# A change to a kernel

A Trainium2 kernel in raw Bass for eight cores. Each change is traced through the code before it is run; then its result is given, and at the end why.

## The inputs

From the reference program:

~~~python
kernel_name = 'mk_seq_postln_d1_jaxref_4096_0b775b'
def setup_inputs(seed: int = 0):
    np.random.seed(seed)
    _w = jnp.asarray
    def _L0_attn_setup():
        import math
        import jax, jax.numpy as jnp
        import numpy as np
        NH, NKV, HD, THETA = (32, 8, 128, 500000.0)
        def rotate_half(x):
            x1, x2 = jnp.split(x, 2, axis=-1)
            return jnp.concatenate((-x2, x1), axis=-1)
        def rope_cos_sin(seq_len, dim, base, dtype):
            inv_freq = 1.0 / base ** (jnp.arange(0, dim, 2, dtype=jnp.float32) / dim)
            t = jnp.arange(seq_len, dtype=jnp.float32)
            freqs = jnp.outer(t, inv_freq)
            emb = jnp.concatenate((freqs, freqs), -1)
            return (jnp.cos(emb).astype(dtype), jnp.sin(emb).astype(dtype))
        def attention(x, wq, wk, wv, wo):
            B, S, H = x.shape
            n_rep = NH // NKV
            q = (x @ wq.T).reshape(B, S, NH, HD).transpose(0, 2, 1, 3)
            k = (x @ wk.T).reshape(B, S, NKV, HD).transpose(0, 2, 1, 3)
            v = (x @ wv.T).reshape(B, S, NKV, HD).transpose(0, 2, 1, 3)
            cos, sin = rope_cos_sin(S, HD, THETA, x.dtype)
            cos = cos[None, None]
            sin = sin[None, None]
            q = q * cos + rotate_half(q) * sin
            k = k * cos + rotate_half(k) * sin
            k = jnp.repeat(k, n_rep, axis=1)
            v = jnp.repeat(v, n_rep, axis=1)
            scores = jnp.einsum('bhqd,bhkd->bhqk', q, k) / math.sqrt(HD)
            causal = jnp.tril(jnp.ones((S, S), dtype=bool))
            scores = jnp.where(causal, scores, jnp.finfo(scores.dtype).min)
            probs = jax.nn.softmax(scores, axis=-1)
            out = jnp.einsum('bhqk,bhkd->bhqd', probs, v)
            out = out.transpose(0, 2, 1, 3).reshape(B, S, H)
            return out @ wo.T
        key = jax.random.key(seed)
        ks = jax.random.split(key, 5)
        B, S, H = (1, 2048, 4096)
        sc = 1.0 / math.sqrt(H)
        return {'x': jax.random.normal(ks[0], (B, S, H), jnp.float32), 'wq': jax.random.normal(ks[1], (H, H), jnp.float32) * sc, 'wk': jax.random.normal(ks[2], (NKV * HD, H), jnp.float32) * sc, 'wv': jax.random.normal(ks[3], (NKV * HD, H), jnp.float32) * sc, 'wo': jax.random.normal(ks[4], (H, H), jnp.float32) * sc}
    _L0_attn_in = _L0_attn_setup()
    def _L0_ffn_setup():
        import jax, jax.numpy as jnp
        import numpy as np
        key = jax.random.key(seed)
        k1, k2 = jax.random.split(key)
        B, S, D_IN, D_OUT = (4, 2048, 4096, 4096)
        input = jax.random.normal(k1, (B, S, D_IN), dtype=jnp.float32)
        bound = 1.0 / np.sqrt(D_IN)
        weight = jax.random.uniform(k2, (D_OUT, D_IN), dtype=jnp.float32, minval=-bound, maxval=bound)
        scale_param = jnp.ones((D_OUT,), dtype=jnp.float32)
        return {'input': input, 'weight': weight, 'scale_param': scale_param}
    _L0_ffn_in = _L0_ffn_setup()
    _d = {
        "L0_attn_x": _L0_attn_in["x"],
        "L0_attn_wq": _L0_attn_in["wq"],
        "L0_attn_wk": _L0_attn_in["wk"],
        "L0_attn_wv": _L0_attn_in["wv"],
        "L0_attn_wo": _L0_attn_in["wo"],
        "L0_ffn_weight": _L0_ffn_in["weight"],
        "L0_ffn_scale_param": _L0_ffn_in["scale_param"],
    }
    _x0 = _d["L0_attn_x"]
    _d["L0_attn_x"] = jax.random.normal(jax.random.fold_in(jax.random.key(seed), 1), (8, 2048, 4096), dtype=_x0.dtype)
    del _x0
    return _d
~~~

## The kernel

This version passes the check below. Parts that the changes do not touch are left out, as marked.

~~~python
import math
from contextlib import ExitStack
import numpy as np
import concourse.bass as bass
import concourse.mybir as mybir
from concourse.bass_utils import run_bass_kernel_spmd
F32 = mybir.dt.float32
BF16 = mybir.dt.bfloat16
FP8 = mybir.dt.float8e4
AF = mybir.ActivationFunctionType
ALU = mybir.AluOpType
AX = mybir.AxisListType
S, D = 2048, 4096
NH, NKV, HD = 32, 8, 128
GQ = NH // NKV
IC = D // 128
ISCALE = 1.0 / math.sqrt(HD)
NG = NH * 4
PAIRS0 = (0, 2, 6, 12)
N_PAIR = NH * 20
N_QT = 6
N_TILE = 288
def pair_of(p):
    h, i = divmod(p, 20)
    qc = max(q for q in range(4) if PAIRS0[q] <= i)
    return h, qc, 2 * (i - PAIRS0[qc])
def select_no(p):
    h, qc, j0 = pair_of(p)
    return 2 * (h * 4 + qc) + (j0 - 4 * qc) // 2 if j0 >= 4 * qc else None
def last_pair(gi):
    return (gi // 4) * 20 + PAIRS0[gi % 4] + 2 * (gi % 4) + 1
def first_pair(gi):
    return (gi // 4) * 20 + PAIRS0[gi % 4]
TILES = [(k, 0, c) for p in (0, 2) for k in "kvq" for c in (p, p + 1)]
SLOT_TILES = [()]
# ... lines 36 to 42 left out
N_PROJ = len(TILES)
ROPE_NO, VT_NO = {}, {}
# ... lines 45 to 49 left out
ROPE_Q = {(_x[1], _x[2]): ROPE_NO[_t] for _t, _x in enumerate(TILES) if _x[0] == "q"}
ROPE_K = {(_x[1], _x[2]): ROPE_NO[_t] for _t, _x in enumerate(TILES) if _x[0] == "k"}
STRIPS = [("k", 0), ("v", 0), ("q", 0)] + [TILES[t][:2] for t in range(12, N_PROJ, 4)]
def schedule():
    signed = 0
    steps, later = [("start", 0, 0, 32), ("start", 1, 0, 12), ("turn", 0), ("start", 1, 12, 32)], []
    tick, scored = 0, []
    later.append((4, ("turn", 1)))
    def flush():
        for x in sorted([x for x in later if x[0] <= tick], key=lambda x: x[0]):
            later.remove(x)
            steps.append(x[1])
            if x[1][0] == "den":
                later.append((tick + 1, ("norm", x[1][1])))
    def product():
        p = scored.pop(0)
        steps.append(("product", p))
        h, qc, j = pair_of(p)
        if j == 4 * qc + 2:
            later.append((tick + 1, ("out", h * 4 + qc)))
            later.append((tick + 2, ("den", h * 4 + qc)))
    for s in range(1, NH + 1):
        if s < NH:
            pieces = [("piece", t, q) for t in SLOT_TILES[s] for q in range(4)]
        else:
            pieces = [("early", u, c, min(c + 4, 30)) for c in range(0, 30, 4) for u in range(2)]
        pairs = range((s - 1) * 20, s * 20)
        n = max(len(pieces), len(pairs))
        i0 = 6 if s == 1 else 0
        for i in range(n):
            for p in pairs[max(i - i0, 0) * len(pairs) // (n - i0):max(i + 1 - i0, 0) * len(pairs) // (n - i0)]:
                steps.append(("score", p))
                if pair_of(p)[2] >= 4 * pair_of(p)[1]:
                    steps.append(("select", p))
                if p:
                    steps.append(("acc", p - 1))
                if len(scored) == 2:
                    product()
                scored.append(p)
            for x in pieces[i * len(pieces) // n:(i + 1) * len(pieces) // n]:
                steps.append(x)
                if x[0] == "piece" and x[2] == 3 and TILES[x[1]][0] == "v" and VT_NO[x[1]] % 2:
                    later.append((tick + 2, ("turn", VT_NO[x[1]] // 2)))
            j, i1 = divmod(i, 15)
            if j < (len(pieces) // 32 * 2 or s in (4, 8, 12, 16)):
                if i1 in (2, 9):
                    steps.append(("abs", signed + j, i1 // 9))
                elif i1 in (4, 11):
                    steps.append(("sign", signed + j, i1 // 11))
                elif i1 == 13:
                    steps.append(("scale", signed + j))
            tick += 1
            flush()
        signed += len(pieces) // 32 * 2 or s in (4, 8, 12, 16)
    steps.append(("acc", N_PAIR - 1))
    while scored:
        tick += 1
        product()
    while later:
        tick += 1
        flush()
    return steps
STEPS = schedule()
RING = {x: i for i, x in enumerate(x for x in STEPS if x[0] in ("score", "den", "turn", "scale"))}
N_RING = len(RING)
LATE = ([("w", k, w) for w in range(32) for k in (0, 1)] + [("w", k, w) for w in range(32) for k in (2, 3)]
        + [("f", k, w) for w in range(32) for k in (0, 1)] + [("f", k, w) for k in (2, 3, 4) for w in range(32)])
def tokens(stage, k):
    return (k * 512, 512) if stage == "w" or k < 3 else (768 + k * 256, 256)
TILE_NO = {x: u for u, x in enumerate(LATE)}
LATE_STRIPS = [(u, u + 1) for u in range(0, 192, 2)] + [(u, u) for u in range(192, N_TILE)]
STRIP_OF = {u: n for n, (a, b) in enumerate(LATE_STRIPS) for u in (a, b)}
NORMS = [("w", 0), ("w", 1), ("w", 2), ("w", 3), ("f", 0), ("f", 1), ("f", 2), ("f", 3), ("f", 4)]
LAST_OF = [TILE_NO[a, k, 31] for a, k in NORMS]
SUMS_AT = [x + 2 if i < 6 else x + 1 for i, x in enumerate(LAST_OF)]
def norm_items():
    queue, out = [], []
    for u in range(N_TILE):
        n = 1 if u < 192 and u % 8 or 224 <= u < 256 else 2
        out.append(queue[:n] if len(queue) else [])
        queue = queue[n:]
        for m, at in enumerate(SUMS_AT):
            if at == u:
                queue += [(m, w) for w in range(32)]
    queue += [(8, w) for w in range(32)]
    return out + [queue]
ITEMS = norm_items()
ITEM_NO = {x: i for i, x in enumerate(x for y in ITEMS for x in y)}
def build_nc():
    nc = bass.Bass("TRN2", target_bir_lowering=False, dynamic_dma_scratch_size=8192)
    dt = nc.dram_tensor
    i_xt = dt("xt", [IC, 128, S], F32, kind="ExternalInput").ap()
    i_wq = dt("wq_s", [NH, 128, D], F32, kind="ExternalInput").ap()
    i_wk = dt("wk_s", [NKV, 128, D], F32, kind="ExternalInput").ap()
    i_wv = dt("wv_s", [NKV, 128, D], F32, kind="ExternalInput").ap()
    i_wo = dt("wo_s", [IC, 128, D], F32, kind="ExternalInput").ap()
    i_wf = dt("wf_s", [IC, 128, D], F32, kind="ExternalInput").ap()
    i_sp = dt("sp", [128, IC], F32, kind="ExternalInput").ap()
    i_cos = dt("ropecos", [128, S], F32, kind="ExternalInput").ap()
    i_sin2 = dt("ropesin2", [128, S], F32, kind="ExternalInput").ap()
    i_eye = dt("eye128", [128, 128], F32, kind="ExternalInput").ap()
    o_out = dt("out", [IC, 128, S], F32, kind="ExternalOutput").ap()
    d_at = dt("attn_scr", [NH, 128, S], BF16, kind="Internal").ap()
    d_sg = dt("sgn_scr", [IC, 128, D], FP8, kind="Internal").ap()
    d_wo = dt("wo_scr", [IC, 128, D], BF16, kind="Internal").ap()
    d_xa = dt("xa_scr", [IC, 128, S], F32, kind="Internal").ap()
# ... lines 156 to 159 left out
    def sem(name):
        return en(nc.semaphore(name))
    def sems(name, n):
        return [en(nc.semaphore(f"{name}{j}")) for j in range(n)]
    l_const, l_rope, l_sp = sem("l_const"), sem("l_rope"), sem("l_sp")
    l_x, l_s0 = sems("l_x", 2 * IC), sems("l_s0_", 8)
    l_ws, l_wf, l_sgst, l_att = sems("l_ws", 2), sem("l_wf"), sem("l_sgst"), sems("l_att", 2)
    l_wo, l_wl, l_sg, l_out = sem("l_wo"), sems("l_wl", 3), sems("l_sg", 4), sem("l_out")
    l_ah, l_xn, l_xast = sems("l_ah", 10), sems("l_xn", 3), sems("l_xast", 3)
    l_xl, l_nst = sems("l_xl", 3), sems("l_nst", 3)
    g_sel, v_one, t_proj, v_mul, v_rope, a_vt = sem("g_sel"), sem("v_one"), sem("t_proj"), sem("v_mul"), sem("v_rope"), sem("a_vt")
    t_ring, a_ring, a_rcp = sem("t_ring"), sem("a_ring"), sem("a_rcp")
    t_pv, a_pv = sem("t_pv"), sem("a_pv")
    v_sum, v_acc, v_accb, g_att = sem("v_sum"), sem("v_acc"), sem("v_accb"), sem("g_att")
    v_abs, a_sgn, v_cs = sem("v_abs"), sem("a_sgn"), sem("v_cs")
    t_late, v_tf, v_xa, a_sq = sem("t_late"), sem("v_tf"), sem("v_xa"), sem("a_sq")
# ... lines 176 to 178 left out
    XT = sx.enter_context(nc.sbuf_tensor("xtb", [128, IC * S], BF16))
    WS = [sx.enter_context(nc.sbuf_tensor(f"ws{j}", [128, D], BF16)) for j in range(2)]
    sx.close()
    YF = en(nc.sbuf_tensor("yfb", [128, IC * 512], F32))
    en(nc.sbuf_tensor("yfpad", [128, IC * 512], F32))
    W8 = [en(nc.sbuf_tensor(f"sgb{j}", [128, D], FP8)) for j in range(4)]
    EYEB = en(nc.sbuf_tensor("eyeb", [128, 128], BF16))
    ONE128 = en(nc.sbuf_tensor("one128", [128, 128], BF16))
    ONE32 = en(nc.sbuf_tensor("one32", [128, 128], F32))
    CSC = en(nc.sbuf_tensor("csc", [128, IC], F32))
    SPC = en(nc.sbuf_tensor("spc", [128, IC], F32))
    sa = ExitStack()
    ea = sa.enter_context
    COS = ea(nc.sbuf_tensor("cosb", [128, S], F32))
    SIN2 = ea(nc.sbuf_tensor("sin2b", [128, S], F32))
    s0 = ExitStack()
    FIRST = [s0.enter_context(nc.sbuf_tensor(f"first{j}", [128, D], BF16)) for j in range(2)]
    s0.close()
    WF = ea(nc.sbuf_tensor("wf", [128, D // 2], BF16))
    SG = ea(nc.sbuf_tensor("sg", [128, D // 2], FP8))
    PB = [ea(nc.sbuf_tensor(f"pb{j}", [128, 1024], BF16)) for j in range(3)]
    PVS = [ea(nc.sbuf_tensor(f"pvs{j}", [128, 512], F32)) for j in range(2)]
    KT = [ea(nc.sbuf_tensor(f"kt{j}", [128, S], BF16)) for j in range(2)]
    VB = [ea(nc.sbuf_tensor(f"vb{j}", [128, S], BF16)) for j in range(2)]
    QT = [ea(nc.sbuf_tensor(f"qt{j}", [128, 512], BF16)) for j in range(N_QT)]
    ACC = ea(nc.sbuf_tensor("acc", [128, 512], F32))
    ACCB = [ea(nc.sbuf_tensor(f"accb{j}", [128, 512], BF16)) for j in range(2)]
    RDB = [ea(nc.sbuf_tensor(f"rdb{j}", [128, 512], F32)) for j in range(2)]
    ATTN = [ea(nc.sbuf_tensor(f"attn{j}", [128, 512], BF16)) for j in range(2)]
    TMP1 = ea(nc.sbuf_tensor("tmp1", [128, 512], F32))
    VTS = [ea(nc.sbuf_tensor(f"vts{j}", [128, 512], BF16)) for j in range(2)]
    ABSP = ea(nc.sbuf_tensor("absp", [128, 256], F32))
    sa.close()
    sl = ExitStack()
    el = sl.enter_context
    WS.append(el(nc.sbuf_tensor("ws2", [128, D], BF16)))
    XN = [el(nc.sbuf_tensor(f"xn{j}", [128, 512], F32)) for j in range(3)]
    XA = [el(nc.sbuf_tensor(f"xa{j}", [128, 512], F32)) for j in range(3)]
    SQ = [el(nc.sbuf_tensor(f"sq{j}", [128, 512], F32)) for j in range(2)]
    TF = [el(nc.sbuf_tensor(f"tf{j}", [128, 512], F32)) for j in range(2)]
    XL = [el(nc.sbuf_tensor(f"xl{j}", [128, 512], F32)) for j in range(3)]
    NY = [el(nc.sbuf_tensor(f"ny{j}", [128, 512], F32)) for j in range(3)]
    ACS = [el(nc.sbuf_tensor(f"acs{j}", [128, 512], F32)) for j in range(2)]
    ACQ = [el(nc.sbuf_tensor(f"acq{j}", [128, 512], F32)) for j in range(2)]
    MEAN = [el(nc.sbuf_tensor(f"mean{j}", [128, 512], F32)) for j in range(2)]
    RSTD = [el(nc.sbuf_tensor(f"rstd{j}", [128, 512], F32)) for j in range(2)]
    MSQ = el(nc.sbuf_tensor("msq", [128, 512], F32))
    YX = el(nc.sbuf_tensor("yx", [128, 4 * 512], F32))
    sl.close()
    HALF = [XT[:, p * IC * 1024:(p + 1) * IC * 1024] for p in range(2)]
    def rows(k, c, stage="w"):
        t0, nt = tokens(stage, k)
        c0 = c * 1024 + t0 % 1024
        return HALF[t0 // 1024][:, c0:c0 + nt]
    PJ = [en(nc.psum_tensor(f"pj{j}", [128, 512], F32)) for j in range(2)]
    SR = [en(nc.psum_tensor(f"sr{j}", [128, 1024], F32)) for j in range(2)]
    PV = [en(nc.psum_tensor(f"pv{j}", [128, 512], F32)) for j in range(2)]
    LATE_BANKS = [PJ[0][:], PJ[1][:], SR[0][:, 0:512], SR[0][:, 512:1024], SR[1][:, 0:512], SR[1][:, 512:1024]]
    START_BANKS = [SR[0][:, 0:512], SR[0][:, 512:1024], PJ[0][:], PJ[1][:], SR[1][:, 0:512], SR[1][:, 512:1024],
                   PV[0][:], PV[1][:], PJ[0][:], PJ[1][:], SR[0][:, 0:512], SR[0][:, 512:1024]]
    def proj_bank(t):
        return START_BANKS[t] if t < 12 else PJ[t % 2][:]
    def ring_bank(e):
        return SR[e % 2 if e else 1]
    def proj_evacuated(eng, t):
        if t in VT_NO:
            eng.wait_ge(a_vt, VT_NO[t] + 1)
        else:
            eng.wait_ge(v_rope, ROPE_NO[t] + 1)
    def strip(n):
        return WS[n % 3] if n < 64 else W8[(n + 2) % 4]
    def strip_landed(eng, n):
        if n < 64:
            eng.wait_ge(l_wl[n % 3], 16 * (n // 3 + 1))
        else:
            eng.wait_ge(l_sg[n % 4], 16 * (n // 4 - 15))
    def width(u):
        return tokens(*LATE[u][:2])[1]
    def sum_of(u):
        stage, k, w = LATE[u]
        if u < 192:
            return XA[u % 3][:]
        if k == 2:
            return YF[:, w * 512:w * 512 + 512]
        if k == 4:
            return YF[:, 6144 + w * 256:6400 + w * 256]
        return YX[:, w * 256:w * 256 + 256] if w < 8 else YF[:, (w - 8) * 256:(w - 7) * 256]
    def tile_stored(eng, u):
        eng.wait_ge(l_xast[u % 3], 16 * (u // 3 + 1))
    def item_stored(eng, n):
        eng.wait_ge(l_nst[n % 3], 16 * (n // 3 + 1))
    def exponentials_ready(eng, p):
        if select_no(p) is None:
            eng.wait_ge(a_ring, RING["score", p] + 1)
        else:
            eng.wait_ge(g_sel, select_no(p) + 1)
    def tensor_program(t):
        t.wait_ge(v_one, 2)
        t.wait_ge(l_const, 16)
        def start(p, c0, c1):
            for c in range(c0, c1):
                if p == 0 and c % 4 == 0:
                    t.wait_ge(l_s0[c // 4], 48)
                t.wait_ge(l_x[p * IC + c], 16)
                for i in range(6):
                    tile = p * 6 + i
# ... lines 285 to 289 left out
                    if c == IC - 1:
                        mm.then_inc(t_proj, 1)
        def piece(tile, q):
            n, ch = tile // 4, TILES[tile][2]
            if q == 0:
                t.wait_ge(l_ws[n % 2], 16 * ((n - 1) // 2))
                proj_evacuated(t, tile - 2 if tile >= 14 else tile - 4)
            for c in range(q * 8, q * 8 + 8):
                mm = t.matmul(proj_bank(tile), WS[n % 2][:, c * 128:(c + 1) * 128], rows(ch, c),
                              start=(c == 0), stop=(c == IC - 1))
            if q == 3:
                mm.then_inc(t_proj, 1)
        def ring_free(e):
            if e == 0:
                t.wait_ge(v_rope, 4)
            elif e == 1:
                t.wait_ge(a_ring, 1)
            elif e == 2:
                t.wait_ge(v_rope, 8)
            else:
                t.wait_ge(a_ring, e - 1)
        def score(p):
            h, qc, j0 = pair_of(p)
            e = RING["score", p]
# ... lines 314 to 317 left out
            for j in (j0, j0 + 1):
                c0 = max(0, j - 4 * qc) * 128
                po = (j % 2) * 512
                mm = t.matmul(ring_bank(e)[:, po + c0:po + 512], kt[:, j * 128:(j + 1) * 128],
                              QT[gi % N_QT][:, c0:512], start=True, stop=True)
            mm.then_inc(t_ring, 1)
        def product(p):
            h, qc, j0 = pair_of(p)
            gi, vb = h * 4 + qc, VB[(h // GQ) % 2]
            exponentials_ready(t, p)
            if j0 == 0:
                t.wait_ge(a_ring, RING["turn", (h // GQ) * 2 + qc // 2] + 1)
                if gi >= 2:
                    t.wait_ge(a_pv, gi - 1)
                else:
                    t.wait_ge(v_rope, 5 + gi)
            for j in (j0, j0 + 1):
                c0 = max(0, j - 4 * qc) * 128
                po = (j % 2) * 512
                mm = t.matmul(PV[gi % 2][:, c0:512], vb[:, j * 128:(j + 1) * 128], PB[p % 3][:, po + c0:po + 512],
                              start=(j == 0), stop=(j == 4 * qc + 3))
            if j0 == 4 * qc + 2:
                mm.then_inc(t_pv, 1)
        def den(gi):
            e = RING["den", gi]
            ring_free(e)
            t.wait_ge(v_accb, gi + 1)
            t.matmul(ring_bank(e)[:, 0:512], ONE128[:], ACCB[gi % 2][:], start=True, stop=True).then_inc(t_ring, 1)
        def turn(k):
            e = RING["turn", k]
            ring_free(e)
            t.wait_ge(a_vt, 2 * k + 2)
            for b in range(8):
                mm = t.matmul(ring_bank(e)[:, b * 128:(b + 1) * 128], VTS[b // 4][:, b % 4 * 128:b % 4 * 128 + 128],
                              EYEB[:], start=True, stop=True)
            mm.then_inc(t_ring, 1)
        def scale(w):
            e = RING["scale", w]
            ring_free(e)
            t.wait_ge(v_abs, 2 * w + 2)
            t.matmul(ring_bank(e)[:, 0:1], ABSP[:, 0:128], ONE32[:, 0:1], start=True, stop=False)
            t.matmul(ring_bank(e)[:, 0:1], ABSP[:, 128:256], ONE32[:, 0:1], start=False,
                     stop=True).then_inc(t_ring, 1)
        def late(u, c0, c1):
            stage, k, w = LATE[u]
            n = STRIP_OF[u]
            if c0 == 0:
                strip_landed(t, n)
                if u < 2:
                    proj_evacuated(t, N_PROJ - 2 + u)
                elif u < 6:
                    t.wait_ge(a_ring, N_RING)
                elif u < 134:
                    t.wait_ge(v_xa, u - 5)
                else:
                    t.wait_ge(v_tf, u - 5 - 128)
                if stage == "f" and w == 0:
                    t.wait_ge(a_y1, ITEM_NO[min(k, 3), 31] + 1)
            for c in range(c0, c1):
                if stage == "w" and w == 0:
                    if c % 8 == 0:
                        t.wait_ge(l_ah[k // 2 * 5 + c // 8], 16)
                    elif c == 30:
                        t.wait_ge(l_ah[k // 2 * 5 + 4], 16)
                    elif c == 31:
                        t.wait_ge(g_att, NG - 3 + k)
                mm = t.matmul(LATE_BANKS[u % 6][:, 0:width(u)], strip(n)[:, c * 128:(c + 1) * 128], rows(k, c, stage),
                              start=(c == 0), stop=(c == IC - 1))
            if c1 == IC:
                mm.then_inc(t_late, 1)
        def sums(m):
            k = NORMS[m][1] % 2
            t.wait_ge(v_acs, LAST_OF[m] + 1)
            t.wait_ge(v_acq, LAST_OF[m] + 1)
            if m == 0:
                t.wait_ge(a_pv, NG)
            else:
                t.wait_ge(v_mv, 4 * m)
            n = tokens(*NORMS[m])[1]
            t.matmul(PV[0][:, 0:n], ONE32[:], ACS[k][:, 0:n], start=True, stop=True)
            t.matmul(PV[1][:, 0:n], ONE32[:], ACQ[k][:, 0:n], start=True, stop=True).then_inc(t_stat, 1)
        for x in STEPS:
            if x[0] == "start":
# ... lines 401 to 405 left out
            elif x[0] == "product":
                product(x[1])
            elif x[0] == "den":
                den(x[1])
            elif x[0] == "turn":
                turn(x[1])
            elif x[0] == "scale":
                scale(x[1])
            elif x[0] == "early":
                late(*x[1:])
        for u in range(N_TILE):
            late(u, 30 if u < 2 else 0, IC)
            for m in range(9):
                if SUMS_AT[m] == u:
                    sums(m)
        sums(8)
    def vector_program(v):
        v.memset(ONE128[:], 1.0).then_inc(v_one, 1)
        v.memset(ONE32[:], 1.0).then_inc(v_one, 1)
        v.wait_ge(l_rope, 32)
        def rope(tile):
# ... lines 427 to 430 left out
            else:
                dst = QT[(i * 4 + ch) % N_QT][:]
            v.wait_ge(t_proj, tile + 1)
            if r >= 1:
                v.wait_ge(v_rope, r)
# ... lines 436 to 440 left out
            if kind == "k" and i >= 2:
                v.wait_ge(t_ring, RING["score", last_pair((4 * i - 5) * 4 + 3)] + 1)
            if kind == "q" and i * 4 + ch >= N_QT:
                v.wait_ge(t_ring, RING["score", last_pair(i * 4 + ch - N_QT)] + 1)
            v.tensor_add(dst, TMP1[:], psum).then_inc(v_rope, 1)
        n_sum = 0
        def accumulate(p):
            nonlocal n_sum
            h, qc, j0 = pair_of(p)
            gi, pb = h * 4 + qc, PB[p % 3]
            c0, c1 = max(0, j0 - 4 * qc) * 128, max(0, j0 + 1 - 4 * qc) * 128
            exponentials_ready(v, p)
            if n_sum:
                v.wait_ge(v_sum, n_sum)
            if gi >= 1 and j0 == 0:
                v.wait_ge(v_accb, gi)
            if j0 == 0 and qc > 0:
                v.tensor_add(ACC[:], pb[:, 0:512], pb[:, 512:1024]).then_inc(v_acc, 1)
            else:
                if j0 == 0:
                    v.tensor_copy(ACC[:], pb[:, 0:512]).then_inc(v_sum, 1)
                else:
                    v.wait_ge(v_acc, p)
                    v.tensor_add(ACC[:, c0:512], ACC[:, c0:512], pb[:, c0:512]).then_inc(v_sum, 1)
                n_sum += 1
                v.wait_ge(v_sum, n_sum)
                v.tensor_add(ACC[:, c1:512], ACC[:, c1:512], pb[:, 512 + c1:1024]).then_inc(v_acc, 1)
            if j0 == 4 * qc + 2:
                v.wait_ge(v_acc, p + 1)
                if gi >= 2:
                    v.wait_ge(t_ring, RING["den", gi - 2] + 1)
                v.tensor_copy(ACCB[gi % 2][:], ACC[:]).then_inc(v_accb, 1)
        def absolute(w, half):
            v.wait_ge(l_wf, 16 * (2 * w + half + 1))
            if w >= 1:
                v.wait_ge(t_ring, RING["scale", w - 1] + 1)
            v.tensor_reduce(ABSP[:, half * 128:(half + 1) * 128], WF[:].rearrange("p (c o) -> p o c", c=16),
                            AX.X, ALU.add, apply_absolute_value=True).then_inc(v_abs, 1)
        for x in STEPS:
            if x[0] == "start" and x[3] == IC:
                for tile in (0, 1, 4, 5):
                    rope(x[1] * 6 + tile)
            elif x[0] == "piece" and x[2] == 3 and x[1] in ROPE_NO:
                rope(x[1])
            elif x[0] == "acc":
                accumulate(x[1])
            elif x[0] == "abs":
                absolute(x[1], x[2])
        v.wait_ge(a_ring, N_RING)
        v.wait_ge(l_sp, 16)
        v.tensor_scalar(CSC[:], CSC[:], 1.0 / D, 1e-8, op0=ALU.mult, op1=ALU.max).then_inc(v_cs, 1)
        v.wait_ge(v_cs, 1)
        v.tensor_tensor(CSC[:], CSC[:], SPC[:], op=ALU.mult).then_inc(v_cs, 1)
        v.wait_ge(v_cs, 2)
        v.wait_ge(g_att, NG)
        for j in range(2):
            v.wait_ge(l_att[j], 16 * (NG - 4) // 2)
        v.wait_ge(a_rcp, NG)
        v.wait_ge(l_sgst, 32 * IC)
        def evacuate(u):
            stage, k, w = LATE[u]
            nt = width(u)
            v.wait_ge(t_late, u + 1)
            if stage == "f":
                if u >= 130:
                    v.wait_ge(v_xa, u - 1)
                v.tensor_scalar(TF[u % 2][:, 0:nt], LATE_BANKS[u % 6][:, 0:nt], CSC[:, w:w + 1], 1.0e6,
                                op0=ALU.mult, op1=ALU.min).then_inc(v_tf, 1)
            v.wait_ge(l_xn[u % 3], 16 * (u // 3 + 1))
            if 3 <= u < 192:
                tile_stored(v, u - 3)
                v.wait_ge(a_sq, u - 2)
                v.wait_ge(v_acs, u - 2)
            if (stage, k) == ("f", 3) and w >= 8:
                v.wait_ge(v_ny, ITEM_NO[6, (w - 8) // 2] + 1)
            if (stage, k) == ("f", 4):
                v.wait_ge(v_ny, ITEM_NO[6, 12 + w // 2] + 1)
            if stage == "f":
                v.wait_ge(v_tf, u + 1 - 128)
                v.scalar_tensor_tensor(sum_of(u), TF[u % 2][:, 0:nt], -1.0e6, XN[u % 3][:, 0:nt],
                                       op0=ALU.max, op1=ALU.add).then_inc(v_xa, 1)
            else:
                v.tensor_add(XA[u % 3][:], LATE_BANKS[u % 6], XN[u % 3][:]).then_inc(v_xa, 1)
        def norm_before(u):
            stage, k, w = LATE[u]
            i = NORMS.index((stage, k))
            return i - 2 if w == 0 and i >= 2 else None
# ... lines 528 to 547 left out
        def moments(m):
# ... lines 549 to 554 left out
            v.tensor_scalar_mul(mean, PV[0][:, 0:nt], 1.0 / D).then_inc(v_mv, 1)
            v.tensor_scalar(rstd, PV[1][:, 0:nt], 1.0 / D, 1.0e-5, op0=ALU.mult, op1=ALU.add).then_inc(v_mv, 1)
            v.wait_ge(v_mv, 4 * m + 2)
            v.tensor_tensor(MSQ[:, 0:nt], mean, mean, op=ALU.mult).then_inc(v_mv, 1)
# ... lines 559 to 603 left out
    def scalar_program(s):
        def value_tile(tile):
            k = VT_NO[tile]
            s.wait_ge(t_proj, tile + 1)
            if k >= 2:
                s.wait_ge(t_ring, RING["turn", k // 2 - 1] + 1)
            s.copy(VTS[k % 2][:], proj_bank(tile)).then_inc(a_vt, 1)
        def exponential(p):
            h, qc, j0 = pair_of(p)
            e = RING["score", p]
            ps, pb = ring_bank(e), PB[p % 3]
            s.wait_ge(t_ring, e + 1)
            if p >= 3:
                s.wait_ge(v_acc, p - 2)
            if j0 >= 4 * qc:
                c0, c1 = (j0 - 4 * qc) * 128, (j0 + 1 - 4 * qc) * 128
                s.activation(pb[:, c0:512], ps[:, c0:512], AF.Exp, scale=ISCALE)
                s.activation(pb[:, 512 + c1:1024], ps[:, 512 + c1:1024], AF.Exp,
                             scale=ISCALE).then_inc(a_ring, 1)
            else:
                s.activation(pb[:], ps[:], AF.Exp, scale=ISCALE).then_inc(a_ring, 1)
        def output(gi):
            s.wait_ge(t_pv, gi + 1)
            if gi >= 2:
                s.wait_ge(g_att, gi - 1)
            s.copy(PVS[gi % 2][:], PV[gi % 2][:]).then_inc(a_pv, 1)
        def reciprocal(gi):
            e = RING["den", gi]
            s.wait_ge(t_ring, e + 1)
            if gi >= 2:
                s.wait_ge(g_att, gi - 1)
            s.activation(RDB[gi % 2][:], ring_bank(e)[:, 0:512], AF.Ln).then_inc(a_ring, 1)
            s.wait_ge(a_ring, e + 1)
            s.activation(RDB[gi % 2][:], RDB[gi % 2][:], AF.Exp, scale=-1.0).then_inc(a_rcp, 1)
        def turned(k):
            e, g, c0 = RING["turn", k], k // 2, k % 2 * 1024
            s.wait_ge(t_ring, e + 1)
            s.copy(VB[g % 2][:, c0:c0 + 1024], ring_bank(e)[:]).then_inc(a_ring, 1)
        def sign(w, half):
            n = 2 * w + half
            s.wait_ge(v_abs, n + 1)
            if n >= 1:
                s.wait_ge(l_sgst, 16 * n)
            s.activation(SG[:], WF[:], AF.Sign, saturate=False).then_inc(a_sgn, 1)
        def scale(w):
            e = RING["scale", w]
            s.wait_ge(t_ring, e + 1)
            s.copy(CSC[:, w:w + 1], ring_bank(e)[:, 0:1]).then_inc(a_ring, 1)
        for x in STEPS:
            if x[0] == "start" and x[3] == IC:
                for tile in (2, 3):
                    value_tile(x[1] * 6 + tile)
            elif x[0] == "piece" and x[2] == 3 and x[1] in VT_NO:
                value_tile(x[1])
            elif x[0] == "score":
                exponential(x[1])
            elif x[0] == "out":
                output(x[1])
            elif x[0] == "den":
                reciprocal(x[1])
            elif x[0] == "turn":
                turned(x[1])
            elif x[0] == "sign":
                sign(x[1], x[2])
            elif x[0] == "scale":
                scale(x[1])
        def square(u):
            s.wait_ge(v_xa, u + 1)
            if u >= 2:
                s.wait_ge(v_acq, u - 1)
            s.activation(SQ[u % 2][:, 0:width(u)], sum_of(u), AF.Square).then_inc(a_sq, 1)
        def rstd(m):
            k, nt = NORMS[m][1] % 2, tokens(*NORMS[m])[1]
            r = RSTD[k][:, 0:nt]
            s.wait_ge(v_mv, 4 * m + 4)
            s.activation(r, r, AF.Ln).then_inc(a_ln, 1)
            s.wait_ge(a_ln, m + 1)
            s.activation(r, r, AF.Exp, scale=-0.5).then_inc(a_r, 1)
        def operand(m, w):
            n, k = ITEM_NO[m, w], NORMS[m][1]
            s.wait_ge(v_ny, n + 1)
            s.wait_ge(t_late, 64 * (k // 2 + 1))
            c0 = w * 1024 + (k % 2) * 512
            s.copy(HALF[k // 2][:, c0:c0 + 512], NY[n % 3][:]).then_inc(a_y1, 1)
        for u in range(N_TILE):
            square(u)
# ... lines 690 to 696 left out
    def sync_program(y):
        def output_weights(n):
            w = LATE[LATE_STRIPS[n][0]][2]
            y.wait_ge(l_wo, 16 * (w + 1))
            if n >= 3:
                y.wait_ge(t_late, LATE_STRIPS[n - 3][1] + 1)
            y.dma_start(out=WS[n % 3][:], in_=d_wo[w]).then_inc(l_wl[n % 3], 16)
        def attention_output(p, q):
            h0, h1 = ((0, 8), (8, 16), (16, 24), (24, 30), (30, 31))[q]
            y.dma_start(out=HALF[p][:, h0 * 1024:h1 * 1024].rearrange("p (c s) -> p c s", c=h1 - h0),
                        in_=d_at[h0:h1, :, p * 1024:(p + 1) * 1024].rearrange("c p s -> p c s")
                        ).then_inc(l_ah[p * 5 + q], 16)
# ... lines 709 to 713 left out
                src = i_xt
            else:
                src = d_y1
                item_stored(y, ITEM_NO[min(k, 3), w])
            t0, nt = tokens(stage, k)
            y.dma_start(out=XN[u % 3][:, 0:nt], in_=src[w][:, t0:t0 + nt]).then_inc(l_xn[u % 3], 16)
        y.wait_ge(l_x[8], 16)
        y.dma_start(out=COS[:], in_=i_cos).then_inc(l_rope, 16)
        y.dma_start(out=SIN2[:], in_=i_sin2).then_inc(l_rope, 16)
        y.dma_start(out=SPC[:], in_=i_sp).then_inc(l_sp, 16)
        for x in STEPS:
            if x[0] == "norm":
                gi = x[1]
                h, qc = gi // 4, gi % 4
                if h < NH - 1:
                    y.wait_ge(g_att, gi + 1)
                    y.dma_start(out=d_at[h][:, qc * 512:(qc + 1) * 512], in_=ATTN[gi % 2][:]
                                ).then_inc(l_att[gi % 2], 16)
                if (h, qc) == (NH - 2, 3):
                    for j in range(2):
                        y.wait_ge(l_att[j], 16 * (NG - 4) // 2)
                    for p in range(2):
                        attention_output(p, 4)
            elif x[0] == "sign":
                w, half = x[1], x[2]
                y.wait_ge(a_sgn, 2 * w + half + 1)
                y.dma_start(out=d_sg[w][:, half * 2048:(half + 1) * 2048], in_=SG[:]).then_inc(l_sgst, 16)
            elif x[0] == "piece" and x[1:] == (N_PROJ - 2, 0):
                y.wait_ge(t_proj, N_PROJ - 2)
                output_weights(0)
                for j in range(2):
                    y.wait_ge(l_att[j], 16 * (NG - 8) // 2)
                for q in range(4):
                    attention_output(0, q)
            elif x[0] == "early" and x[1:3] == (0, 0):
                y.wait_ge(t_proj, N_PROJ)
                output_weights(1)
                y.wait_ge(v_rope, len(ROPE_NO))
                output_weights(2)
                for u in range(2):
                    residual(u)
                for q in range(4):
                    attention_output(1, q)
        y.wait_ge(g_att, NG)
        y.wait_ge(a_ring, N_RING)
        y.wait_ge(t_ring, N_RING)
        y.wait_ge(a_rcp, NG)
        y.wait_ge(l_sgst, 32 * IC)
        def item_load(n, m, w):
            stage, k = NORMS[m]
            if n >= 3:
                y.wait_ge(v_ny, n - 2)
            tile_stored(y, TILE_NO[stage, k, w])
            y.dma_start(out=XL[n % 3][:], in_=(d_xa if stage == "w" else d_yf)[w][:, k * 512:(k + 1) * 512]
                        ).then_inc(l_xl[n % 3], 16)
        def signs(n):
            if n < 68:
                y.wait_ge(t_late, LATE_STRIPS[61 if n < 66 else 63][1] + 1)
            else:
                y.wait_ge(t_late, LATE_STRIPS[n - 4][1] + 1)
            y.dma_start(out=W8[(n + 2) % 4][:], in_=d_sg[LATE[LATE_STRIPS[n][0]][2]]).then_inc(l_sg[n % 4], 16)
        for u in range(N_TILE):
            n = STRIP_OF[u] + 2
# ... lines 777 to 785 left out
        for j in range(3):
            y.wait_ge(l_nst[j], 16 * len(range(j, ITEM_NO[8, 0], 3)))
        y.wait_ge(l_out, 16 * 4)
    def gpsimd_program(g):
        g.dma_start(out=EYEB[:], in_=i_eye).then_inc(l_const, 16)
        def weights_strip(n):
            src, i = {"q": i_wq, "k": i_wk, "v": i_wv}[STRIPS[n][0]], STRIPS[n][1]
            if n >= 4:
                g.wait_ge(t_proj, max(4 * (n - 1), 12))
            g.dma_start(out=WS[n % 2][:], in_=src[i]).then_inc(l_ws[n % 2], 16)
        for p in range(2):
            for c in range(IC):
                if p == 0 and c % 4 == 0:
                    cols = slice(c * 128, c * 128 + 512)
                    for st, src in ((FIRST[0], i_wk), (FIRST[1], i_wv), (WS[0], i_wq)):
                        g.dma_start(out=st[:, cols], in_=src[0][:, cols]).then_inc(l_s0[c // 4], 16)
                if (p, c) == (1, 24):
                    weights_strip(3)
                g.dma_start(out=HALF[p][:, c * 1024:(c + 1) * 1024], in_=i_xt[c][:, p * 1024:(p + 1) * 1024]
                            ).then_inc(l_x[p * IC + c], 16)
        def weights(w, half):
            n = 2 * w + half
            if n >= 1:
                g.wait_ge(a_sgn, n)
                g.wait_ge(v_abs, n)
            g.dma_start(out=WF[:], in_=i_wf[w][:, half * 2048:(half + 1) * 2048]).then_inc(l_wf, 16)
        def normalize(gi):
            h, qc = gi // 4, gi % 4
            g.wait_ge(a_rcp, gi + 1)
            g.wait_ge(a_pv, gi + 1)
            if h == NH - 1:
                g.wait_ge(t_proj, N_PROJ)
                dst = rows(qc, h)
            else:
                dst = ATTN[gi % 2][:]
                if gi >= 2:
                    g.wait_ge(l_att[gi % 2], 16 * (gi // 2))
            g.tensor_tensor(dst, PVS[gi % 2][:], RDB[gi % 2][:], op=ALU.mult).then_inc(g_att, 1)
        def select(p):
            h, qc, j0 = pair_of(p)
            c0 = (j0 - 4 * qc) * 128
            blocks = PB[p % 3][:, c0:c0 + 768].rearrange("p (b s) -> p b s", b=6)[:, 0:6:5, :]
            g.wait_ge(a_ring, RING["score", p] + 1)
            g.affine_select(blocks, blocks, pattern=[[0, 2], [1, 128]], compare_op=ALU.is_ge, fill=0.0,
                            base=0, channel_multiplier=-1).then_inc(g_sel, 1)
        g.wait_ge(t_proj, 12)
        weights(0, 0)
        g.dma_start(out=d_wo[0], in_=i_wo[0]).then_inc(l_wo, 16)
        for x in STEPS:
            if x[0] == "piece" and x[2] == 0 and x[1] % 4 == 0:
                n = x[1] // 4
                if 4 <= n + 1 < len(STRIPS):
                    weights_strip(n + 1)
                if TILES[x[1]][0] == "q":
                    w = TILES[x[1]][1]
                    g.dma_start(out=d_wo[w], in_=i_wo[w]).then_inc(l_wo, 16)
            elif x[0] == "select":
                select(x[1])
            elif x[0] == "norm":
                normalize(x[1])
            elif x[0] == "sign" and x[1:] != (31, 1):
                weights(*divmod(2 * x[1] + x[2] + 1, 2))
        def tile_store(u):
            stage, k, w = LATE[u]
            g.wait_ge(v_xa, u + 1)
            g.dma_start(out=(d_xa if stage == "w" else d_yf)[w][:, k * 512:(k + 1) * 512],
                        in_=XA[u % 3][:]).then_inc(l_xast[u % 3], 16)
        def last_store(w):
            g.wait_ge(v_ny, ITEM_NO[8, 0] + w // 8 + 1)
            g.dma_start(out=o_out[w:w + 8, :, 1792:2048].rearrange("w p s -> p w s"),
                        in_=YF[:, 6144 + w * 256:6144 + (w + 8) * 256].rearrange("p (w s) -> p w s", w=8)
                        ).then_inc(l_out, 16)
        def item_store(n, m, w):
            stage, k = NORMS[m]
            t0, nt = tokens(stage, k)
            g.wait_ge(v_ny, n + 1)
            g.dma_start(out=(d_y1 if stage == "w" else o_out)[w][:, t0:t0 + nt],
                        in_=NY[n % 3][:, 0:nt]).then_inc(l_nst[n % 3], 16)
# ... lines 864 to 878 left out
_NC_CACHE = None
def _strips(w):
    n = w.shape[0] // 128
    return np.ascontiguousarray(w.reshape(n, 128, IC, 128).transpose(0, 3, 2, 1)).reshape(n, 128, D)
def _host_prep(L0_attn_x, L0_attn_wq, L0_attn_wk, L0_attn_wv, L0_attn_wo,
# ... lines 884 to 890 left out
    sinT = np.sin(emb).astype(np.float32).T
    sin2 = sinT.copy()
    sin2[0:64, :] *= -1.0
    sin2 = np.ascontiguousarray(sin2)
    eye = np.eye(128, dtype=np.float32)
    shared = {
        "wq_s": _strips(L0_attn_wq), "wk_s": _strips(L0_attn_wk), "wv_s": _strips(L0_attn_wv),
        "wo_s": _strips(L0_attn_wo), "wf_s": _strips(L0_ffn_weight),
        "sp": np.ascontiguousarray(L0_ffn_scale_param.reshape(IC, 128).T),
        "ropecos": cosT, "ropesin2": sin2, "eye128": eye,
    }
    per_core = []
    for b in range(8):
        m = dict(shared)
# ... lines 905 to 907 left out
def kernel(L0_attn_x, L0_attn_wq, L0_attn_wk, L0_attn_wv, L0_attn_wo,
# ... lines 909 to 917 left out
    if _NC_CACHE is None:
        _NC_CACHE = build_nc()
# ... lines 920 to 924 left out
~~~

## The check

Each version is built for the chip and then run in the instruction-level simulator with its race detector on. The run must end, and the outputs must be finite and agree with the reference within bounds. A version can fail by a data race, a semaphore race, a deadlock, NaN or inf, wrong values, a read of memory that it has not written, or a refusal by the build. The simulator fills memory that was never written with NaN and refuses most reads of bytes that still belong to an earlier tile.

## Change 1, to the kernel above

~~~diff
--- before.py
+++ after.py
@@ -86,18 +86,23 @@
                 if len(scored) == 2:
                     product()
                 scored.append(p)
-            for x in pieces[i * len(pieces) // n:(i + 1) * len(pieces) // n]:
+            if s == NH - 1:
+                some = pieces[8 * i // 5:8 * (i + 1) // 5] if i < 5 else pieces[
+                    8 + 8 * (i - 5) // 15:8 + 8 * (i - 4) // 15]
+            else:
+                some = pieces[i * len(pieces) // n:(i + 1) * len(pieces) // n]
+            for x in some:
                 steps.append(x)
                 if x[0] == "piece" and x[2] == 3 and TILES[x[1]][0] == "v" and VT_NO[x[1]] % 2:
                     later.append((tick + 2, ("turn", VT_NO[x[1]] // 2)))
             j, i1 = divmod(i, 15)
             if j < (len(pieces) // 32 * 2 or s in (4, 8, 12, 16)):
-                if i1 in (2, 9):
-                    steps.append(("abs", signed + j, i1 // 9))
-                elif i1 in (4, 11):
-                    steps.append(("sign", signed + j, i1 // 11))
-                elif i1 == 13:
-                    steps.append(("scale", signed + j))
+                if i1 in (2, 6, 10, 14):
+                    steps.append(("sign", signed + j, i1 // 4))
+                elif i1 in (0, 4, 8, 12):
+                    steps.append(("abs", signed + j, i1 // 4))
+                elif i1 in (1, 5, 9, 13):
+                    steps.append(("rowload", signed + j, i1 // 4))
             tick += 1
             flush()
         signed += len(pieces) // 32 * 2 or s in (4, 8, 12, 16)
@@ -110,7 +115,7 @@
         flush()
     return steps
 STEPS = schedule()
-RING = {x: i for i, x in enumerate(x for x in STEPS if x[0] in ("score", "den", "turn", "scale"))}
+RING = {x: i for i, x in enumerate(x for x in STEPS if x[0] in ("score", "den", "turn"))}
 N_RING = len(RING)
 LATE = ([("w", k, w) for w in range(32) for k in (0, 1)] + [("w", k, w) for w in range(32) for k in (2, 3)]
         + [("f", k, w) for w in range(32) for k in (0, 1)] + [("f", k, w) for k in (2, 3, 4) for w in range(32)])
@@ -121,7 +126,7 @@
 STRIP_OF = {u: n for n, (a, b) in enumerate(LATE_STRIPS) for u in (a, b)}
 NORMS = [("w", 0), ("w", 1), ("w", 2), ("w", 3), ("f", 0), ("f", 1), ("f", 2), ("f", 3), ("f", 4)]
 LAST_OF = [TILE_NO[a, k, 31] for a, k in NORMS]
-SUMS_AT = [x + 2 if i < 6 else x + 1 for i, x in enumerate(LAST_OF)]
+SUMS_AT = [x + (2 if i < 6 else 4 if i == 6 else 1) for i, x in enumerate(LAST_OF)]
 def norm_items():
     queue, out = [], []
     for u in range(N_TILE):
@@ -144,6 +149,7 @@
     i_wv = dt("wv_s", [NKV, 128, D], F32, kind="ExternalInput").ap()
     i_wo = dt("wo_s", [IC, 128, D], F32, kind="ExternalInput").ap()
     i_wf = dt("wf_s", [IC, 128, D], F32, kind="ExternalInput").ap()
+    i_wr = dt("wf_r", [IC, 128, D], F32, kind="ExternalInput").ap()
     i_sp = dt("sp", [128, IC], F32, kind="ExternalInput").ap()
     i_cos = dt("ropecos", [128, S], F32, kind="ExternalInput").ap()
     i_sin2 = dt("ropesin2", [128, S], F32, kind="ExternalInput").ap()
@@ -164,6 +170,7 @@
     l_const, l_rope, l_sp = sem("l_const"), sem("l_rope"), sem("l_sp")
     l_x, l_s0 = sems("l_x", 2 * IC), sems("l_s0_", 8)
     l_ws, l_wf, l_sgst, l_att = sems("l_ws", 2), sem("l_wf"), sem("l_sgst"), sems("l_att", 2)
+    l_wr = sem("l_wr")
     l_wo, l_wl, l_sg, l_out = sem("l_wo"), sems("l_wl", 3), sems("l_sg", 4), sem("l_out")
     l_ah, l_xn, l_xast = sems("l_ah", 10), sems("l_xn", 3), sems("l_xast", 3)
     l_xl, l_nst = sems("l_xl", 3), sems("l_nst", 3)
@@ -194,8 +201,9 @@
     s0 = ExitStack()
     FIRST = [s0.enter_context(nc.sbuf_tensor(f"first{j}", [128, D], BF16)) for j in range(2)]
     s0.close()
-    WF = ea(nc.sbuf_tensor("wf", [128, D // 2], BF16))
-    SG = ea(nc.sbuf_tensor("sg", [128, D // 2], FP8))
+    WF = ea(nc.sbuf_tensor("wf", [128, D // 4], BF16))
+    SG = ea(nc.sbuf_tensor("sg", [128, D // 4], FP8))
+    WR = ea(nc.sbuf_tensor("wr", [128, D // 4], F32))
     PB = [ea(nc.sbuf_tensor(f"pb{j}", [128, 1024], BF16)) for j in range(3)]
     PVS = [ea(nc.sbuf_tensor(f"pvs{j}", [128, 512], F32)) for j in range(2)]
     KT = [ea(nc.sbuf_tensor(f"kt{j}", [128, S], BF16)) for j in range(2)]
@@ -207,7 +215,7 @@
     ATTN = [ea(nc.sbuf_tensor(f"attn{j}", [128, 512], BF16)) for j in range(2)]
     TMP1 = ea(nc.sbuf_tensor("tmp1", [128, 512], F32))
     VTS = [ea(nc.sbuf_tensor(f"vts{j}", [128, 512], BF16)) for j in range(2)]
-    ABSP = ea(nc.sbuf_tensor("absp", [128, 256], F32))
+    ABSP = ea(nc.sbuf_tensor("absp", [128, 4 * IC], F32))
     sa.close()
     sl = ExitStack()
     el = sl.enter_context
@@ -351,13 +359,6 @@
                 mm = t.matmul(ring_bank(e)[:, b * 128:(b + 1) * 128], VTS[b // 4][:, b % 4 * 128:b % 4 * 128 + 128],
                               EYEB[:], start=True, stop=True)
             mm.then_inc(t_ring, 1)
-        def scale(w):
-            e = RING["scale", w]
-            ring_free(e)
-            t.wait_ge(v_abs, 2 * w + 2)
-            t.matmul(ring_bank(e)[:, 0:1], ABSP[:, 0:128], ONE32[:, 0:1], start=True, stop=False)
-            t.matmul(ring_bank(e)[:, 0:1], ABSP[:, 128:256], ONE32[:, 0:1], start=False,
-                     stop=True).then_inc(t_ring, 1)
         def late(u, c0, c1):
             stage, k, w = LATE[u]
             n = STRIP_OF[u]
@@ -409,8 +410,6 @@
                 den(x[1])
             elif x[0] == "turn":
                 turn(x[1])
-            elif x[0] == "scale":
-                scale(x[1])
             elif x[0] == "early":
                 late(*x[1:])
         for u in range(N_TILE):
@@ -470,12 +469,11 @@
                 if gi >= 2:
                     v.wait_ge(t_ring, RING["den", gi - 2] + 1)
                 v.tensor_copy(ACCB[gi % 2][:], ACC[:]).then_inc(v_accb, 1)
-        def absolute(w, half):
-            v.wait_ge(l_wf, 16 * (2 * w + half + 1))
-            if w >= 1:
-                v.wait_ge(t_ring, RING["scale", w - 1] + 1)
-            v.tensor_reduce(ABSP[:, half * 128:(half + 1) * 128], WF[:].rearrange("p (c o) -> p o c", c=16),
-                            AX.X, ALU.add, apply_absolute_value=True).then_inc(v_abs, 1)
+        def absolute(w, q):
+            n = 4 * w + q
+            v.wait_ge(l_wr, 16 * (n + 1))
+            v.tensor_reduce(ABSP[:, q * IC + w:q * IC + w + 1], WR[:], AX.X, ALU.add,
+                            apply_absolute_value=True).then_inc(v_abs, 1)
         for x in STEPS:
             if x[0] == "start" and x[3] == IC:
                 for tile in (0, 1, 4, 5):
@@ -486,17 +484,23 @@
                 accumulate(x[1])
             elif x[0] == "abs":
                 absolute(x[1], x[2])
+        v.wait_ge(v_abs, 4 * IC)
+        v.tensor_add(CSC[:], ABSP[:, 0:IC], ABSP[:, IC:2 * IC]).then_inc(v_cs, 1)
+        v.tensor_add(ABSP[:, 2 * IC:3 * IC], ABSP[:, 2 * IC:3 * IC], ABSP[:, 3 * IC:4 * IC]).then_inc(v_cs, 1)
+        v.wait_ge(v_cs, 2)
+        v.tensor_add(CSC[:], CSC[:], ABSP[:, 2 * IC:3 * IC]).then_inc(v_cs, 1)
+        v.wait_ge(v_cs, 3)
         v.wait_ge(a_ring, N_RING)
         v.wait_ge(l_sp, 16)
         v.tensor_scalar(CSC[:], CSC[:], 1.0 / D, 1e-8, op0=ALU.mult, op1=ALU.max).then_inc(v_cs, 1)
-        v.wait_ge(v_cs, 1)
+        v.wait_ge(v_cs, 4)
         v.tensor_tensor(CSC[:], CSC[:], SPC[:], op=ALU.mult).then_inc(v_cs, 1)
-        v.wait_ge(v_cs, 2)
+        v.wait_ge(v_cs, 5)
         v.wait_ge(g_att, NG)
         for j in range(2):
             v.wait_ge(l_att[j], 16 * (NG - 4) // 2)
         v.wait_ge(a_rcp, NG)
-        v.wait_ge(l_sgst, 32 * IC)
+        v.wait_ge(l_sgst, 64 * IC)
         def evacuate(u):
             stage, k, w = LATE[u]
             nt = width(u)
@@ -639,16 +643,12 @@
             e, g, c0 = RING["turn", k], k // 2, k % 2 * 1024
             s.wait_ge(t_ring, e + 1)
             s.copy(VB[g % 2][:, c0:c0 + 1024], ring_bank(e)[:]).then_inc(a_ring, 1)
-        def sign(w, half):
-            n = 2 * w + half
-            s.wait_ge(v_abs, n + 1)
+        def sign(w, q):
+            n = 4 * w + q
+            s.wait_ge(l_wf, 16 * (n + 1))
             if n >= 1:
                 s.wait_ge(l_sgst, 16 * n)
             s.activation(SG[:], WF[:], AF.Sign, saturate=False).then_inc(a_sgn, 1)
-        def scale(w):
-            e = RING["scale", w]
-            s.wait_ge(t_ring, e + 1)
-            s.copy(CSC[:, w:w + 1], ring_bank(e)[:, 0:1]).then_inc(a_ring, 1)
         for x in STEPS:
             if x[0] == "start" and x[3] == IC:
                 for tile in (2, 3):
@@ -665,8 +665,6 @@
                 turned(x[1])
             elif x[0] == "sign":
                 sign(x[1], x[2])
-            elif x[0] == "scale":
-                scale(x[1])
         def square(u):
             s.wait_ge(v_xa, u + 1)
             if u >= 2:
@@ -717,12 +715,20 @@
                 item_stored(y, ITEM_NO[min(k, 3), w])
             t0, nt = tokens(stage, k)
             y.dma_start(out=XN[u % 3][:, 0:nt], in_=src[w][:, t0:t0 + nt]).then_inc(l_xn[u % 3], 16)
+        def weight_rows(n):
+            if n >= 1:
+                y.wait_ge(v_abs, n)
+            y.dma_start(out=WR[:], in_=i_wr[n // 4][:, n % 4 * 1024:(n % 4 + 1) * 1024]).then_inc(l_wr, 16)
         y.wait_ge(l_x[8], 16)
         y.dma_start(out=COS[:], in_=i_cos).then_inc(l_rope, 16)
         y.dma_start(out=SIN2[:], in_=i_sin2).then_inc(l_rope, 16)
         y.dma_start(out=SPC[:], in_=i_sp).then_inc(l_sp, 16)
+        y.wait_ge(t_proj, 12)
+        weight_rows(0)
         for x in STEPS:
-            if x[0] == "norm":
+            if x[0] == "rowload" and x[1:] != (IC - 1, 3):
+                weight_rows(4 * x[1] + x[2] + 1)
+            elif x[0] == "norm":
                 gi = x[1]
                 h, qc = gi // 4, gi % 4
                 if h < NH - 1:
@@ -735,9 +741,9 @@
                     for p in range(2):
                         attention_output(p, 4)
             elif x[0] == "sign":
-                w, half = x[1], x[2]
-                y.wait_ge(a_sgn, 2 * w + half + 1)
-                y.dma_start(out=d_sg[w][:, half * 2048:(half + 1) * 2048], in_=SG[:]).then_inc(l_sgst, 16)
+                w, q = x[1], x[2]
+                y.wait_ge(a_sgn, 4 * w + q + 1)
+                y.dma_start(out=d_sg[w][:, q * 1024:(q + 1) * 1024], in_=SG[:]).then_inc(l_sgst, 16)
             elif x[0] == "piece" and x[1:] == (N_PROJ - 2, 0):
                 y.wait_ge(t_proj, N_PROJ - 2)
                 output_weights(0)
@@ -758,7 +764,8 @@
         y.wait_ge(a_ring, N_RING)
         y.wait_ge(t_ring, N_RING)
         y.wait_ge(a_rcp, NG)
-        y.wait_ge(l_sgst, 32 * IC)
+        y.wait_ge(l_sgst, 64 * IC)
+        y.wait_ge(v_abs, 4 * IC)
         def item_load(n, m, w):
             stage, k = NORMS[m]
             if n >= 3:
@@ -803,12 +810,10 @@
                     weights_strip(3)
                 g.dma_start(out=HALF[p][:, c * 1024:(c + 1) * 1024], in_=i_xt[c][:, p * 1024:(p + 1) * 1024]
                             ).then_inc(l_x[p * IC + c], 16)
-        def weights(w, half):
-            n = 2 * w + half
+        def weights(n):
             if n >= 1:
                 g.wait_ge(a_sgn, n)
-                g.wait_ge(v_abs, n)
-            g.dma_start(out=WF[:], in_=i_wf[w][:, half * 2048:(half + 1) * 2048]).then_inc(l_wf, 16)
+            g.dma_start(out=WF[:], in_=i_wf[n // 4][:, n % 4 * 1024:(n % 4 + 1) * 1024]).then_inc(l_wf, 16)
         def normalize(gi):
             h, qc = gi // 4, gi % 4
             g.wait_ge(a_rcp, gi + 1)
@@ -829,7 +834,7 @@
             g.affine_select(blocks, blocks, pattern=[[0, 2], [1, 128]], compare_op=ALU.is_ge, fill=0.0,
                             base=0, channel_multiplier=-1).then_inc(g_sel, 1)
         g.wait_ge(t_proj, 12)
-        weights(0, 0)
+        weights(0)
         g.dma_start(out=d_wo[0], in_=i_wo[0]).then_inc(l_wo, 16)
         for x in STEPS:
             if x[0] == "piece" and x[2] == 0 and x[1] % 4 == 0:
@@ -843,8 +848,8 @@
                 select(x[1])
             elif x[0] == "norm":
                 normalize(x[1])
-            elif x[0] == "sign" and x[1:] != (31, 1):
-                weights(*divmod(2 * x[1] + x[2] + 1, 2))
+            elif x[0] == "abs" and x[1:] != (0, 0):
+                weights(4 * x[1] + x[2])
         def tile_store(u):
             stage, k, w = LATE[u]
             g.wait_ge(v_xa, u + 1)
@@ -895,6 +900,7 @@
     eye = np.eye(128, dtype=np.float32)
     shared = {
         "wq_s": _strips(L0_attn_wq), "wk_s": _strips(L0_attn_wk), "wv_s": _strips(L0_attn_wv),
+        "wf_r": np.ascontiguousarray(L0_ffn_weight.reshape(IC, 128, D)),
         "wo_s": _strips(L0_attn_wo), "wf_s": _strips(L0_ffn_weight),
         "sp": np.ascontiguousarray(L0_ffn_scale_param.reshape(IC, 128).T),
         "ropecos": cosT, "ropesin2": sin2, "eye128": eye,
~~~

### Trace

1. Hunks in diff order.
 - `schedule`: slot s=31 gets a new spread of `pieces`; abs/sign become quarters, `rowload` is added, `scale` goes.
 - `RING`: no `scale` entries.
 - `SUMS_AT[6]`: +1 becomes +4.
 - New input `wf_r`, new semaphore `l_wr`.
 - `WF`, `SG` halved; `WR` (4 KiB) added; `ABSP` 1024 to 512 B per partition.
 - Tensor, scalar: `scale` removed.
 - Vector: `absolute` reads `WR`; `CSC` is built by three adds; `v_cs` runs to 5; `l_sgst` waits 64*IC.
 - Scalar `sign`, sync `weight_rows`/sign store, gpsimd `weights`: quarter indices and new waits.
 - Host: `wf_r`.

2. Space. The group behind `sa` is, in KiB: COS 0–8, SIN2 8–16, WF 16–18, SG 18–19, WR 19–23, PB 23–29, PVS 29–33, KT 33–41, VB 41–49, QT 49–55, ACC 55–57, ACCB 57–59, RDB 59–63, ATTN 63–65, TMP1 65–67, VTS 67–69, ABSP 69–69.5, so 71168 B. XT with WS is 147456 B (YF, pad and W8 also make 147456). Constants are 256+256+512+128+128 = 1280 B. The sum is 219904. The Trainium skill gives 224 KiB active; less the 8192 B scratch that the code sets, about 221,000 remain. It fits by about 1,100 B; lines 176–178 are unseen.

3. Do shifted overlays collide? `FIRST` is 16–32, now ending inside PVS[1]; it still misses KT. WR and WF are first loaded after `y.wait_ge(t_proj, 12)` and `g.wait_ge(t_proj, 12)`, when all twelve starting tiles are done and with them every read of FIRST. The late group is WS2 0–8, XN 8–14, XA 14–20, SQ 20–24, TF 24–28, XL 28–34, NY 34–40, ACS 40–44, ACQ 44–48, MEAN 48–52, RSTD 52–56, MSQ 56–58, YX 58–66. New overlaps are XA/SQ with WR, XL[0] with PB[2], ACS with KT[1], MEAN with VB[1]. Vector owns the WR reads and waits `v_abs` 128 before any XA write; SQ is written after `v_xa`. Sync waits `g_att` NG, which needs `a_pv` NG (all products) and `a_rcp` NG (all sums, via den), so PB, KT and VB are finished before XL. Vector waits the same `g_att`. The early XN[0..1] loads touch only SIN2, after the last rope. Closed.

4. Quarter indices. For i1 = 0,4,8,12 `i1 // 4` gives 0..3; for 1,5,9,13 also; for 2,6,10,14 also. A slot with j below 1 needs i up to 14 and has n≥20; with two jobs it has at least 32 pieces, so i reaches 29. Every w gets four of each, and `signed` advances by the same expression as before, so the total stays 32 and n runs 0..127.

5. WF/SG chain. `weights(0)` comes first; each abs step but (0,0) issues `weights(4w+q)` after `a_sgn` ≥ n, meaning sign n-1 has read WF. Sign n waits `l_wf` 16(n+1) and `l_sgst` 16n; the store waits `a_sgn` n+1. At n=1: load after sign 0, sign waits l_wf 32 and l_sgst 16. At n=127: l_wf 2048, l_sgst 2032, final total 2048 = 64*32. Could two DMAs share a semaphore in flight? Load n follows sign n-1, which waited for load n-1; the stores likewise. The removed `v_abs` wait protected a vector read of WF that no longer exists.

6. WR chain. Load 0 precedes the loop. rowload (w,q) issues load n=4w+q+1 after `v_abs` n; abs (w,q) stands one tick earlier. Abs n waits `l_wr` 16(n+1). At n=64: load after v_abs 64, abs waits 1040. Last: rowload (31,3) is skipped, load 127 comes at (31,2). One load is in flight at a time. It is F32 to F32, so sync needs no cast; the gpsimd WF load still casts, which the Trainium skill ties to that queue. Does the new `t_proj` 12 wait starve rope of COS? COS, SIN2 and SPC are issued before it.

7. Values. Old CSC[o,w] was the sum of |W[128w+o, :]|, by ones-matmul over strips. `wf_r[w][p]` is row 128w+p; quarter q goes to column q*32+w. Adding columns 0:32, 32:64, 64:96, 96:128 gives the same sum, in fp32 rather than bf16. The reduction output is [128,1] from [128,1024], legal for VectorE in SBUF.

8. Same-engine hazards in the CSC tail. The skill warns that DRAIN does not protect a read after write. `v_abs` 128 precedes the first add; the first two adds touch different columns; `v_cs` 2 precedes the third, 3 the `tensor_scalar`, 4 the multiply, 5 the use. No scalar writer of CSC remains.

9. Ring renumbering. Scores start at i=7 of s=1 and turn 1 lands after i=3, so e=0,1 are the turns and e=2 score 0, as `ring_free` expects. No scale step existed before these. Score, den and turn each raise `a_ring` and `t_ring` once in STEPS order, so `a_ring ≥ e-1` frees the bank of e-2. No `RING["scale"]` remains in printed code.

10. Slot 31. Counting the 32 jobs as 4 plus 14 two-job slots suggests slot 31 has 16 pieces, although SLOT_TILES is unseen. The first formula emits 0..7 over i<5; the second 8..15, ending 8+8*15//15 = 16. Piece (N_PROJ-2, 0) is piece 8, now at i=6. Sync there waits l_att 16*(NG-8)/2: can it wait for a store of its own not yet issued? Head 29's last pair is 599; its product falls at i=1, out after i=1, den after i=2, norm after i=3. That precedes i=6. QT: rope 125 at i=4 needs score 599; 126 at i=12 needs 601; 127 at i=19 needs 605, scored at i=5. All are earlier steps. HALF[0] is overwritten after t_proj N_PROJ-2, when both tiles of its tokens are done.

11. SUMS_AT[6] is 223+4 = 227. Items m=5 end at u=225; m=6 run 228..255 (28), then 256–257. FIFO numbering is unchanged. Vector's own wait: evacuate 232 needs item (6,0), at 228; 255 needs (6,11), at 239; 256 needs (6,12), at 240; 287 needs (6,27), at 255. `sums(6)` after late(227) needs evacuation only through 222, and m=8 first uses ACS[0] at 256. The vector and scalar loop bodies are left out; nothing printed conflicts.

12. The riskiest new access is the `WR` reload, closed by `y.wait_ge(v_abs, n)` and `l_wr`; next is the earlier `attention_output`, closed by norm 119 standing at i=3. No printed fault survives. The forecast is a pass, with residual doubt on hidden late-loop lines and the margin of about 1,100 B.

Verdict before the run: it passes the check (chance of passing: 86 in 100).

### Result

The version passed the check. It also gave the right result on a Trainium2 chip.

## Why change 1 passed

A near version read memory that it had not written, or went out of bounds:

~~~text
RuntimeError: Attempt to read data for sbuf tensor first1 (id: 23) accessed memory that's potentially conflicting with
  - kt0 (line 208, 
~~~

From that version to this one:

~~~diff
--- before.py
+++ after.py
@@ -204,4 +204,5 @@
     WF = ea(nc.sbuf_tensor("wf", [128, D // 4], BF16))
     SG = ea(nc.sbuf_tensor("sg", [128, D // 4], FP8))
+    WR = ea(nc.sbuf_tensor("wr", [128, D // 4], F32))
     PB = [ea(nc.sbuf_tensor(f"pb{j}", [128, 1024], BF16)) for j in range(3)]
     PVS = [ea(nc.sbuf_tensor(f"pvs{j}", [128, 512], F32)) for j in range(2)]
@@ -215,5 +216,4 @@
     TMP1 = ea(nc.sbuf_tensor("tmp1", [128, 512], F32))
     VTS = [ea(nc.sbuf_tensor(f"vts{j}", [128, 512], BF16)) for j in range(2)]
-    WR = ea(nc.sbuf_tensor("wr", [128, D // 4], F32))
     ABSP = ea(nc.sbuf_tensor("absp", [128, 4 * IC], F32))
     sa.close()
@@ -724,5 +724,5 @@
         y.dma_start(out=SIN2[:], in_=i_sin2).then_inc(l_rope, 16)
         y.dma_start(out=SPC[:], in_=i_sp).then_inc(l_sp, 16)
-        y.wait_ge(l_x[2 * IC - 1], 16)
+        y.wait_ge(t_proj, 12)
         weight_rows(0)
         for x in STEPS:
~~~

The delicate place is the overlay of `FIRST` on the attention buffers. COS and SIN2 fill KiB 0–16 of the group, so `FIRST[0]` is 16–24 and `FIRST[1]` is 24–32. `start(1, …)` still reads both while vector, after `start(0, …)`, ropes k tiles into `KT[0]`. Nothing printed orders those writes after the last read, so `KT[0]` must begin at 32 or later.

Before the change WF (4), SG (2), PB (6) and PVS (4) put it exactly at 32. Halving WF and SG removes 3 KiB. The line `WR = ea(nc.sbuf_tensor("wr", [128, D // 4], F32))`, placed before `PB`, gives back 4, so `KT[0]` begins at 33.

The near version declared `WR` after `VTS`. There PB is 19–25, PVS 25–29 and `KT[0]` 29–33, on the upper 3 KiB of `first1`. Its message names that pair, `first1` against `kt0`; the instructions are likely a start matmul and a k rope.

In its new place `WR` (19–23) lies on `first0`, so its first load must follow the last read of `FIRST[0]`. `y.wait_ge(t_proj, 12)` ensures that; the older `l_x[2 * IC - 1]` wait proves only that x landed. The new place with the older wait was not run. The layout rule comes from the code, the refused read from the message.

The trace in hindsight. The forecast was right. Step 3 decided it: FIRST "still misses KT", and `t_proj` 12 precedes the WR load.

One clause of step 11 is false: "needs evacuation only through 222". `sums(6)` waits `v_acs` and `v_acq` at 224, through tile 223; `late(227)` itself waits `v_tf` 94, through 221.

Step 3's list, "New overlaps are XA/SQ with WR, XL[0] with PB[2], ACS with KT[1], MEAN with VB[1]", is incomplete: XA[2] with SG, MSQ with ACC and YX with ACCB[1] are also new, and so are shifted single slots such as XL[2] with PVS[1]. The `l_sgst`, `g_att` and `a_rcp` waits cover them.

Steps 2, 10 and 11 leaned on left-out lines: 176–178, SLOT_TILES, and the late loops. The pass settles those doubts for the simulator; the chip gave the right result too.

To carry over. When a change resizes buffers in a stacked SBUF group that a short-lived buffer overlays, recompute every later start against that buffer's end. For any buffer moved onto it, check that the first write waits for its last reader, not merely for a load.
